# A change to a kernel

A Trainium2 kernel in Tile for eight cores. Each change is traced through the code before it is run; then its result is given, and at the end why.

## The inputs

From the reference program:

~~~python
kernel_name = 'mk_adj_preln_d1_adj_r2_12b02e'
~~~

The reference program's inputs, by name, type and shape, before any split over the cores:

~~~text
x: bfloat16 [8, 1024, 256]
adj: bfloat16 [8, 1024, 1024]
L0_gnn_W1: bfloat16 [512, 256]
L0_gnn_b1: bfloat16 [512]
L0_gnn_gamma: bfloat16 [512]
L0_gnn_beta: bfloat16 [512]
L0_gnn_W2: bfloat16 [256, 512]
L0_gnn_b2: bfloat16 [256]
~~~

## The kernel

This version passes the check below.

~~~python
from concourse import bass, mybir
import concourse.tile as tile
from concourse.masks import make_identity
from concourse.libnrt import get_dma_mask_from_physical, logical_to_physical_core_id, PhysicalAddress
F32 = mybir.dt.float32
BF16 = mybir.dt.bfloat16
I32 = mybir.dt.int32
ACT = mybir.ActivationFunctionType
OP = mybir.AluOpType
ENG = mybir.EngineType
MESH = ("core_a", "core_b", "hbm")
P = 128
KB = 8
D = 256
HID = 512
EPS = 1e-5
TINY = 1.1754944e-38
def input_shard_spec():
    return {"x": (MESH, None, None), "adj": (MESH, None, None)}
def kernel(tc, ins, outs):
    nc = tc.nc
    x, adj = ins["x"], ins["adj"]
    W1, b1 = ins["L0_gnn_W1"], ins["L0_gnn_b1"]
    gamma, beta = ins["L0_gnn_gamma"], ins["L0_gnn_beta"]
    W2, b2 = ins["L0_gnn_W2"], ins["L0_gnn_b2"]
    out = outs[0]
    out_v = out.rearrange("r (k p) d -> p r k d", p=P)
    pe, dve, act, pool = nc.tensor, nc.vector, nc.scalar, nc.gpsimd
    with (
        tc.sbuf_pool(name="sb", bufs=1) as sb,
        tc.sbuf_pool(name="wk", bufs=3) as wk,
        tc.psum_pool(name="ps", bufs=1) as ps,
    ):
        every = [sb.tile([P, 8, D], BF16, name=f"every{k}") for k in range(KB)]
        y = sb.tile([P, KB, D], BF16, name="y")
        x_sb = sb.tile([P, KB, D], BF16, name="x_sb")
        adj_sb = sb.tile([P, KB, 1024], BF16, name="adj_sb")
        x_v = x[0].rearrange("(k p) d -> p k d", p=P)
        adj_v = adj[0].rearrange("(k p) e -> p k e", p=P)
        b1_sb = sb.tile([4, P], BF16, name="b1_sb")
        gamma_b = sb.tile([P, HID], BF16, name="gamma_b")
        w2_sb = sb.tile([P, 2, HID], BF16, name="w2_sb")
        wrow = sb.tile([P, 1024], BF16, name="wrow")
        seed = sb.tile([P, HID], BF16, name="seed")
        sel = sb.tile([P, P], BF16, name="sel")
        hc = sb.tile([P, 2, D], F32, name="hc")
        beta_b = sb.tile([P, HID], BF16, name="beta_b")
        b2_b = sb.tile([P, D], BF16, name="b2_b")
        ident = sb.tile([P, P], BF16, name="ident")
        ones = sb.tile([P, 1], BF16, name="ones")
        epsc = sb.tile([P, 1], F32, name="epsc")
        junkw = sb.tile([P, 512], BF16, name="junkw")
        h_sb = sb.tile([P, KB, D + 8], BF16, name="h_sb")
        mv = sb.tile([P, KB, 2], F32, name="mv")
        rs = sb.tile([P, KB], F32, name="rs")
        nmr = sb.tile([P, KB], F32, name="nmr")
        H = sb.tile([P, KB, 1024], BF16, name="H")
        HT = sb.tile([P, KB, 1024], BF16, name="HT")
        deg = sb.tile([P, KB], F32, name="deg")
        Be = sb.tile([P, KB], F32, name="Be")
        m1 = sb.tile([P, KB, D], BF16, name="m1")
        Ds = sb.tile([P, KB], F32, name="Ds")
        Dr = sb.tile([P, KB], F32, name="Dr")
        Dn = sb.tile([P, KB], F32, name="Dn")
        Dnh = sb.tile([P, KB], BF16, name="Dnh")
        Dnb = sb.tile([P, 1024], F32, name="Dnb")
        dprod = sb.tile([P, KB, 1024], BF16, name="dprod")
        wmean = sb.tile([P, 2], F32, name="wmean")
        vec = sb.tile([P, 4], F32, name="vec")
        w1t = sb.tile([P, 2, HID], BF16, name="w1t")
        fold = sb.tile([P, 512], F32, name="fold")
        w2g = sb.tile([P, 2, HID], BF16, name="w2g")
        w2n = sb.tile([P, 2, HID], BF16, name="w2n")
        wsum = sb.tile([P, 2], F32, name="wsum")
        w2c = sb.tile([P, 4, D + 16], BF16, name="w2c")
        vprod = sb.tile([P, 2, HID], F32, name="vprod")
        vcol = sb.tile([P, 2], F32, name="vcol")
        v_dram = tc.dram_tile([D], F32, name="v_dram")
        v_b = sb.tile([P, D], F32, name="v_b")
        base = sb.tile([P, KB, D], F32, name="base")
        xb = sb.tile([P, KB, D], F32, name="xb")
        tT = sb.tile([P, 2, 1024], BF16, name="tT")
        rT = sb.tile([P, 4, 1024], BF16, name="rT")
        r2T = sb.tile([P, 4, 1024], BF16, name="r2T")
        xw2 = sb.tile([P, KB, D], BF16, name="xw2")
        mom = sb.tile([P, KB, 2], F32, name="mom")
        var = sb.tile([P, KB], F32, name="var")
        rstd = sb.tile([P, KB], F32, name="rstd")
        m2 = sb.tile([P, KB, D], BF16, name="m2")
        Hb = lambda k, e: H[:, k, e * P : (e + 1) * P]
        b1c = lambda hb: vec[:, hb : hb + 1]
        def acc(shape, name, dt=F32):
            return ps.tile(shape, dt, name=name, tag="acc", bufs=7)
        def side(shape, name, dt=F32):
            return ps.tile(shape, dt, name=name, tag="side", bufs=1)
        def load(eng, t, src):
            eng.dma_start(out=t, in_=src)
        def bn(k):
            st = wk.tile([P, 6], F32, name="bst")
            dve.bn_stats(st[:], x_sb[:, k, :])
            return st
        def aggr(k, st):
            dve.bn_aggr(mv[:, k, :], st[:])
        def root(lo, hi):
            act.activation(rs[:, lo:hi], mv[:, lo:hi, 1], ACT.Abs_reciprocal_sqrt, bias=epsc[:])
        def coef(lo, hi):
            dve.scalar_tensor_tensor(nmr[:, lo:hi], mv[:, lo:hi, 0], -1.0, rs[:, lo:hi], OP.mult, OP.mult)
        def center(k):
            dve.tensor_scalar(hc[:, k, :], x_sb[:, k, :], mv[:, k, 0:1], None, OP.subtract)
        def norm_centered(k):
            act.activation(h_sb[:, k, 0:D], hc[:, k, :], ACT.Relu, scale=rs[:, k : k + 1])
        def norm_act(k):
            act.activation(h_sb[:, k, 0:D], x_sb[:, k, :], ACT.Relu, bias=nmr[:, k : k + 1], scale=rs[:, k : k + 1])
        def compare(k):
            dve.tensor_scalar(H[:, k, :], adj_sb[:, k, :], 0.0, None, OP.not_equal)
        def gamma_bcast():
            dve.stream_shuffle(gamma_b[:].bitcast(I32), seed[:].bitcast(I32), [0] * 32)
        wbs = {}
        def wrow_mm(i, lo, hi):
            if lo == 0:
                wbs[i] = (acc if i else side)([P, 512], "wbs")
            pe.matmul(wbs[i][:, lo:hi], lhsT=sel[:], rhs=adj_sb[:, 0, i * 512 + lo : i * 512 + hi], start=True, stop=True)
        def wrow_out(i):
            act.copy(wrow[:, i * 512 : (i + 1) * 512], wbs[i][:])
        def transpose_load(g):
            c, e = g // 2 * 512, g % 2 * 4
            nc.sync.dma_start_transpose(out=HT[:, e : e + 4, c : c + 512], in_=adj[0, c : c + 512, e * P : (e + 4) * P])
        def transpose_compare(g, i=None):
            c = g // 2 * 512
            for e in [g % 2 * 4 + 2 * j for j in range(2) if i is None or i == j]:
                dve.tensor_scalar(HT[:, e : e + 2, c : c + 512], HT[:, e : e + 2, c : c + 512], 0.0, None, OP.not_equal)
        sps = {}
        def s_row(k, es=range(KB)):
            for e in es:
                if k == 0:
                    sps[e] = (side if e == KB - 1 else acc)([P, D + 1], "sp")
                pe.matmul(sps[e][:], lhsT=Hb(k, e), rhs=h_sb[:, k, 0 : D + 1], start=k == 0, stop=k == KB - 1)
        def s_scale(lo, hi):
            for e in range(lo, hi):
                dve.tensor_scalar(deg[:, e : e + 1], sps[e][:, D : D + 1], 1.0, None, OP.max)
            dve.reciprocal(Be[:, lo:hi], deg[:, lo:hi])
        def s_out(e):
            if e < 7:
                act.activation(m1[:, e, :], sps[e][:, 0:D], ACT.Copy, scale=Be[:, e : e + 1])
            else:
                dve.tensor_scalar(m1[:, e, :], sps[e][:, 0:D], Be[:, e : e + 1], None, OP.mult)
        def d_row(k):
            dve.scalar_tensor_tensor(dprod[:, k, :], H[:, k, :], 1.0, wrow[:], OP.mult, OP.mult, accum_out=Ds[:, k : k + 1])
        def d_prod(eng, k):
            eng.tensor_tensor(dprod[:, k, :], H[:, k, :], wrow[:], OP.mult)
        def d_fold(k):
            pool.tensor_tensor(fold[:], dprod[:, k, 0:512], dprod[:, k, 512:1024], OP.add)
            pool.tensor_tensor(fold[:, 0:D], fold[:, 0:D], fold[:, D : 2 * D], OP.add)
        def d_sum(k):
            act.activation(dprod[:, k, :], dprod[:, k, :], ACT.Copy, accum_out=Ds[:, k : k + 1])
        def dn(ch):
            ks = slice(ch * 4, ch * 4 + 4)
            dve.tensor_scalar(Dr[:, ks], Ds[:, ks], TINY, None, OP.max)
            dve.reciprocal(Dr[:, ks], Dr[:, ks])
            dve.scalar_tensor_tensor(Dnh[:, ks], Ds[:, ks], 0.0, Dr[:, ks], OP.is_gt, OP.mult)
            dve.scalar_tensor_tensor(Dn[:, ks], Ds[:, ks], 0.0, Dr[:, ks], OP.is_gt, OP.mult)
        tps = {}
        def t_mm(ch, db, lo, hi):
            if lo == 0:
                tps[ch, db] = acc([P, 512], "tps")
            for e in range(lo, hi):
                pe.matmul(tps[ch, db][:], lhsT=m1[:, e, db * P : (db + 1) * P], rhs=HT[:, e, ch * 512 : (ch + 1) * 512], start=e == 0, stop=e == KB - 1)
        def t_out(ch, db):
            cs = slice(ch * 512, (ch + 1) * 512)
            dve.tensor_tensor(tT[:, db, cs], tps[ch, db][:], Dnb[:, cs], OP.mult)
        def dn_row(ch):
            dps = side([P, 512], "dps")
            for j in range(4):
                k = ch * 4 + j
                pe.matmul(dps[:, j * P : (j + 1) * P], lhsT=Dnh[:, k : k + 1].to_broadcast([P, P]), rhs=ident[:], start=j == 0, stop=j == 3)
            act.copy(Dnb[:, ch * 512 : (ch + 1) * 512], dps[:])
        rps = {}
        def r_mm(ch, hb, db):
            if db == 0:
                rps[hb] = acc([P, 512], "rps")
            pe.matmul(rps[hb][:], lhsT=w1t[:, db, hb * P : (hb + 1) * P], rhs=tT[:, db, ch * 512 : (ch + 1) * 512], start=db == 0, stop=db == 1)
        def r_out(ch, hb):
            cs = slice(ch * 512, (ch + 1) * 512)
            act.activation(rT[:, hb, cs], rps[hb][:], ACT.Relu, bias=b1c(hb))
            dve.tensor_tensor(r2T[:, hb, cs], rT[:, hb, cs], rT[:, hb, cs], OP.mult)
        xps = {}
        def xw2_mm(k, lo=0, hi=D + 1):
            if lo == 0:
                xps[k] = (side if k == 7 else acc)([P, D + 2], "xps")
            for hb in range(4):
                pe.matmul(xps[k][:, lo:hi], lhsT=rT[:, hb, k * P : (k + 1) * P], rhs=w2c[:, hb, lo:hi], start=lo == 0 and hb == 0, stop=False)
        def r2_halve(ch):
            cs = slice(ch * 512, (ch + 1) * 512)
            dve.tensor_tensor(r2T[:, 0:2, cs], r2T[:, 0:2, cs], r2T[:, 2:4, cs], OP.add)
        def r2_sum(ch):
            cs = slice(ch * 512, (ch + 1) * 512)
            dve.tensor_tensor(r2T[:, 0, cs], r2T[:, 0, cs], r2T[:, 1, cs], OP.add)
        def xw2_ssq(k):
            pe.matmul(xps[k][:, D + 1 : D + 2], lhsT=r2T[:, 0, k * P : (k + 1) * P], rhs=ones[:], start=False, stop=True)
            dve.tensor_copy(mom[:, k, :], xps[k][:, D : D + 2])
        def norms(ch, between=lambda: None):
            ks = slice(ch * 4, ch * 4 + 4)
            dve.tensor_tensor(var[:, ks], mom[:, ks, 0], mom[:, ks, 0], OP.mult)
            between()
            dve.tensor_tensor(var[:, ks], mom[:, ks, 1], var[:, ks], OP.subtract)
            dve.tensor_scalar(var[:, ks], var[:, ks], 0.0, None, OP.max)
            act.activation(rstd[:, ks], var[:, ks], ACT.Abs_reciprocal_sqrt, bias=epsc[:])
        def xw2_out(k):
            if k % 2 == 0:
                act.activation(xw2[:, k, :], xps[k][:, 0:D], ACT.Copy, scale=rstd[:, k : k + 1])
            else:
                dve.tensor_scalar(xw2[:, k, :], xps[k][:, 0:D], rstd[:, k : k + 1], None, OP.mult)
        mps = {}
        def m_mm(e, lo, hi):
            if lo == 0:
                mps[e] = acc([P, D], "mps")
            for k in range(lo, hi):
                pe.matmul(mps[e][:], lhsT=Hb(k, e), rhs=xw2[:, k, :], start=k == 0, stop=k == KB - 1)
        def m_out(e):
            dve.scalar_tensor_tensor(m2[:, e, :], mps[e][:], Be[:, e : e + 1], v_b[:], OP.mult, OP.add)
        with tc.manual_schedule(engines={ENG.SP, ENG.PE, ENG.DVE, ENG.Activation, ENG.Pool}):
            row = lambda v: v.rearrange("(o d) -> o d", o=1)
            pool.memset(seed[:], 0.0)
            load(nc.sync, x_sb[:, 0:2, :], x_v[:, 0:2, :])
            xl = lambda k: load(nc.sync, x_sb[:, k : k + 2, :], x_v[:, k : k + 2, :])
            al = lambda k: load(nc.sync, adj_sb[:, k, :], adj_v[:, k, :])
            al(0)
            xl(2)
            al(1)
            xl(4)
            al(2)
            al(3)
            al(4)
            xl(6)
            al(5)
            al(6)
            load(nc.sync, seed[0:P:32, :], row(gamma).to_broadcast([4, HID]))
            al(7)
            for g in range(3):
                transpose_load(g)
            transpose_load(3)
            load(nc.sync, w2_sb[:], W2.rearrange("(a p) d -> p a d", p=P))
            nc.sync.dma_start_transpose(out=w1t[:], in_=W1[:, :])
            load(nc.sync, beta_b[:], row(beta).to_broadcast([P, HID]))
            load(nc.sync, b2_b[:], row(b2).to_broadcast([P, D]))
            dve.memset(junkw[:], 0.0)
            dve.memset(epsc[:], EPS)
            act.activation(rstd[:, 0:1], epsc[:], ACT.Abs_reciprocal_sqrt, bias=epsc[:])
            load(nc.scalar, b1_sb[:], b1.rearrange("(a p) -> a p", p=P))
            pool.memset(sel[:], 0.0)
            pool.memset(sel[0:1, :], 1.0)
            make_identity(nc, ident[:])
            pool.memset(h_sb[:, :, D : D + 1], 1.0)
            pool.memset(ones[:], 1.0 / HID)
            pool.memset(w2c[:, :, D : D + 1], 1.0 / HID)
            def warm(n):
                wps = side([P, 512], "wps")
                for i in range(n):
                    pe.matmul(wps[:], lhsT=junkw[:, 0:P], rhs=junkw[:], start=True, stop=True)
            warm(6)
            wrow_mm(0, 0, 512)
            wrow_mm(1, 0, 256)
            vps = acc([P, 4], "vps", BF16)
            pe.transpose(vps[:], b1_sb[:], ident[0:4, 0:4])
            aggr(0, bn(0))
            root(0, 1)
            center(0)
            compare(0)
            norm_centered(0)
            wrow_out(0)
            act.copy(vec[:], vps[:])
            st = [None, bn(1), bn(2)]
            aggr(1, st[1])
            aggr(2, st[2])
            root(1, 3)
            center(1)
            norm_centered(1)
            compare(1)
            coef(2, 3)
            norm_act(2)
            most = (0, 1, 2, 3, 4, 5, 7)
            s_row(0, most)
            wrow_mm(1, 256, 512)
            s_row(1, most)
            st3 = bn(3)
            aggr(3, st3)
            root(3, 4)
            wrow_out(1)
            compare(2)
            s_row(2, most)
            for k in range(3):
                s_row(k, (6,))
            st4 = bn(4)
            coef(3, 4)
            aggr(4, st4)
            norm_act(3)
            root(4, 5)
            compare(3)
            s_row(3)
            st5 = bn(5)
            coef(4, 5)
            norm_act(4)
            aggr(5, st5)
            root(5, 6)
            compare(4)
            s_row(4)
            st6 = bn(6)
            aggr(6, st6)
            coef(5, 6)
            norm_act(5)
            compare(5)
            root(6, 7)
            s_row(5)
            st7 = bn(7)
            aggr(7, st7)
            coef(6, 7)
            root(7, 8)
            norm_act(6)
            compare(6)
            coef(7, 8)
            norm_act(7)
            compare(7)
            d_prod(dve, 1)
            gamma_bcast()
            for es in (range(4), range(4, KB)):
                s_row(6, es)
                s_row(7, es)
            d_prod(pool, 0)
            d_sum(0)
            for k in range(4, KB):
                d_prod(pool, k)
            d_fold(7)
            s_scale(0, 2)
            s_scale(2, 4)
            transpose_compare(0, 0)
            transpose_compare(0, 1)
            s_scale(4, 8)
            d_prod(dve, 2)
            for e in range(7):
                s_out(e)
            transpose_compare(1)
            s_out(7)
            d_row(3)
            d_sum(1)
            d_sum(2)
            transpose_compare(2)
            def w2_scale(eng, a):
                eng.tensor_tensor(w2g[:, a, :], w2_sb[:, a, :], gamma_b[:], OP.mult)
            def w2_sum(a):
                act.activation(w2g[:, a, :], w2g[:, a, :], ACT.Copy, accum_out=wsum[:, a : a + 1])
            dn(0)
            def w2_center(a):
                dve.tensor_scalar(w2n[:, a, :], w2g[:, a, :], wmean[:, a : a + 1], None, OP.subtract)
                nc.sync.dma_start_transpose(out=w2c[:, :, a * P : (a + 1) * P], in_=w2n[:, a, :])
            d_sum(4)
            d_sum(5)
            transpose_compare(3)
            w2_scale(dve, 0)
            w2_scale(pool, 1)
            for e in range(4):
                t_mm(0, 0, e, e + 1)
                t_mm(0, 1, e, e + 1)
            t_mm(0, 0, 4, 8)
            t_mm(0, 1, 4, 8)
            t_mm(1, 0, 0, 4)
            dn_row(0)
            t_mm(1, 1, 0, 4)
            d_sum(6)
            act.activation(fold[:, 0:D], fold[:, 0:D], ACT.Copy, accum_out=Ds[:, 7:8])
            w2_sum(0)
            w2_sum(1)
            t_out(0, 0)
            t_out(0, 1)
            dn(1)
            dve.tensor_scalar(wmean[:], wsum[:], 1.0 / HID, None, OP.mult)
            w2_center(0)
            w2_center(1)
            t_mm(1, 0, 4, 8)
            t_mm(1, 1, 4, 8)
            pool.tensor_tensor(vprod[:], w2_sb[:], beta_b[:].unsqueeze(1).to_broadcast([P, 2, HID]), OP.mult)
            dn_row(1)
            t_out(1, 0)
            t_out(1, 1)
            for hb in range(4):
                r_mm(0, hb, 0)
                r_mm(0, hb, 1)
                r_out(0, hb)
            r2_halve(0)
            r2_sum(0)
            for hbs in ((0, 1), (2, 3)):
                for db in range(2):
                    for hb in hbs:
                        r_mm(1, hb, db)
                for hb in hbs:
                    r_out(1, hb)
            for a in range(2):
                act.activation(vprod[:, a, :], vprod[:, a, :], ACT.Copy, accum_out=vcol[:, a : a + 1])
            nc.sync.dma_start(out=v_dram[:].rearrange("(a p) -> p a", p=P), in_=vcol[:])
            nc.sync.dma_start(out=v_b[:], in_=row(v_dram).to_broadcast([P, D]))
            r2_halve(1)
            pool.tensor_tensor(xb[:], x_sb[:], b2_b[:].unsqueeze(1).to_broadcast([P, KB, D]), OP.add)
            pool.tensor_tensor(base[:], xb[:], h_sb[:, :, 0:D], OP.add)
            for k in range(3):
                xw2_mm(k, 0, P)
            for k in range(3):
                xw2_mm(k, P, D + 1)
                xw2_ssq(k)
            xw2_mm(3)
            xw2_ssq(3)
            norms(0, lambda: r2_sum(1))
            for k in range(4):
                xw2_out(k)
            for k in range(4, KB):
                xw2_mm(k)
            for k in range(4, KB):
                xw2_ssq(k)
            norms(1)
            for k in range(4, KB):
                xw2_out(k)
            for lo in (0, 2):
                for e in range(4):
                    m_mm(e, lo, lo + 2)
            for e in range(4):
                m_mm(e, 4, 8)
                m_out(e)
            for e in range(4, KB):
                m_mm(e, 0, KB)
                m_out(e)
            for k in range(KB):
                yps = acc([P, D], "yps")
                for e in range(KB):
                    pe.matmul(yps[:], lhsT=HT[:, e, k * P : (k + 1) * P], rhs=m2[:, e, :], start=e == 0, stop=e == KB - 1)
                dve.scalar_tensor_tensor(y[:, k, :], yps[:], Dn[:, k : k + 1], base[:, k, :], OP.mult, OP.add)
        sems = [(0, 1), (2, 3)] + [(k + 2, k + 2) for k in range(2, KB)]
        with tc.collective(replica_groups=[list(range(8))], shared_outs=[t[:] for t in every], sems=KB + 2) as cc:
            for arm in tc.SwitchCoreId([ENG.Pool, ENG.SP], n=256):
                rank = arm.logical % 8
                src = int(arm) % 128
                dst = logical_to_physical_core_id(arm.logical - rank, arm.node_id_4, trn_type="TRN2")
                if rank == 0:
                    cc.wait_entry_barrier(synchronizes=[t[:] for t in every])
                    def sent(r):
                        other = logical_to_physical_core_id(arm.logical + r, arm.node_id_4, trn_type="TRN2")
                        return get_dma_mask_from_physical(other, dst).bit_count()
                    def own(lo, hi):
                        nc.sync.dma_start(out=out_v[:, 0, lo:hi, :], in_=y[:, lo:hi, :])
                    def others(r0, r1, k):
                        inc = sum(sent(r) for r in range(r0, r1))
                        cc.wait_inc(cc.sems[sems[k][r0 // 4]], inc, acquire=[every[k][:, r0:r1, :]])
                        nc.sync.dma_start(out=out_v[:, r0:r1, k, :], in_=every[k][:, r0:r1, :])
                    own(0, 1)
                    own(1, 2)
                    others(1, 4, 0)
                    others(4, 8, 0)
                    others(1, 4, 1)
                    others(4, 8, 1)
                    own(2, 4)
                    for k in range(2, KB - 1):
                        others(1, 8, k)
                    own(4, 8)
                    others(1, 8, KB - 1)
                else:
                    pa = PhysicalAddress.from_phys(dst, node_id=arm.node_id_4)
                    mask = get_dma_mask_from_physical(src, dst)
                    for k in range(KB):
                        cc.remote_dma(
                            every[k][:, rank, :], y[:, k, :], remote_sem=cc.sems[sems[k][rank // 4]],
                            pid=pa.pnc, routing_id=pa.rid, dma_engine_mask=mask,
                        )
~~~

## The check

Each version is built for the chip and then run in the instruction-level simulator with its race detector on. The run must end, and the outputs must be finite and agree with the reference within bounds. A version can fail by a data race, a semaphore race, a deadlock, NaN or inf, wrong values, a read of memory that it has not written, or a refusal by the build. The simulator fills memory that was never written with NaN and refuses most reads of bytes that still belong to an earlier tile. Tile gives a tile its slot at its first write; tiles of one tag take their slots in the order in which the code first writes them, while other ready work may be reordered; a deadlock over slots is found when the kernel is built.

## Change 1, to the kernel above

~~~diff
--- before.py
+++ after.py
@@ -83,7 +83,6 @@
         rT = sb.tile([P, 4, 1024], BF16, name="rT")
         r2T = sb.tile([P, 4, 1024], BF16, name="r2T")
         xw2 = sb.tile([P, KB, D], BF16, name="xw2")
-        mom = sb.tile([P, KB, 2], F32, name="mom")
         var = sb.tile([P, KB], F32, name="var")
         rstd = sb.tile([P, KB], F32, name="rstd")
         m2 = sb.tile([P, KB, D], BF16, name="m2")
@@ -197,13 +196,11 @@
             dve.tensor_tensor(r2T[:, 0, cs], r2T[:, 0, cs], r2T[:, 1, cs], OP.add)
         def xw2_ssq(k):
             pe.matmul(xps[k][:, D + 1 : D + 2], lhsT=r2T[:, 0, k * P : (k + 1) * P], rhs=ones[:], start=False, stop=True)
-            dve.tensor_copy(mom[:, k, :], xps[k][:, D : D + 2])
-        def norms(ch, between=lambda: None):
+            mean = xps[k][:, D : D + 1]
+            dve.scalar_tensor_tensor(var[:, k : k + 1], mean, mean, xps[k][:, D + 1 : D + 2], OP.mult, OP.subtract)
+        def norms(ch):
             ks = slice(ch * 4, ch * 4 + 4)
-            dve.tensor_tensor(var[:, ks], mom[:, ks, 0], mom[:, ks, 0], OP.mult)
-            between()
-            dve.tensor_tensor(var[:, ks], mom[:, ks, 1], var[:, ks], OP.subtract)
-            dve.tensor_scalar(var[:, ks], var[:, ks], 0.0, None, OP.max)
+            dve.tensor_scalar(var[:, ks], var[:, ks], -1.0, 0.0, OP.mult, OP.max)
             act.activation(rstd[:, ks], var[:, ks], ACT.Abs_reciprocal_sqrt, bias=epsc[:])
         def xw2_out(k):
             if k % 2 == 0:
@@ -407,7 +404,8 @@
                 xw2_ssq(k)
             xw2_mm(3)
             xw2_ssq(3)
-            norms(0, lambda: r2_sum(1))
+            norms(0)
+            r2_sum(1)
             for k in range(4):
                 xw2_out(k)
             for k in range(4, KB):
~~~

### Trace

1. The diff, hunk by hunk.
 - Hunk 1 drops the SBUF tile `mom` ([P, 8, 2] F32, 64 bytes per partition).
 - Hunk 2, in `xw2_ssq`, replaces the copy of two PSUM columns into `mom` with one `scalar_tensor_tensor`. It reads `xps[k]` columns 256 and 257 and writes `var[:, k : k + 1]`.
 - Hunk 2, in `norms`, drops the `between` parameter. One `tensor_scalar` with -1.0/mult and 0.0/max replaces three DVE operations on `var[:, ks]`.
 - Hunk 3 calls `norms(0)` and then `r2_sum(1)`, instead of placing `r2_sum(1)` inside `norms`.
 - Tags, semaphores, collectives and the `xps` shapes are unchanged.

2. Is `mom` still read anywhere? Its uses were the copy in `xw2_ssq` and the two `tensor_tensor` lines in `norms`, and all three are gone. `norms(1)` passes no second argument, so the new signature fits both calls. Removing the tile shrinks SBUF by 64 bytes per partition. Nothing dangles here.

3. Is the new arithmetic right? Column D of `w2c` holds 1/HID, so `xps[k][:, 256]` is the mean of `rT` over 512 hidden units. `ones` is also 1/HID, so column 257 is the mean of the squares. With faithful reads the new line gives mean*mean - ssq, which is minus the variance. `norms` then computes max(-1.0 * var, 0.0), the same clamped variance as before. For k = 0, column 0 of `var` is written; for k = 3, column 3; for k = 7, column 7. `norms(0)` reads 0:4 after k = 0..3, and `norms(1)` reads 4:8 after k = 4..7. Every column has a writer before its first read, and the sign is consistent.

4. Does moving `r2_sum(1)` break a reader? It adds `r2T[:, 1, 512:1024]` into `r2T[:, 0, 512:1024]`. Its input comes from `r2_halve(1)`, issued earlier on DVE. Its readers are `xw2_ssq(4)` to `xw2_ssq(7)`, printed after the `xw2_out` loop for k = 0..3. The sum still precedes all four in the code, so the dependency is recorded. The earlier `xw2_ssq(0..3)` read columns 0:512 of the same tile, outside the written range. That question closes.

5. Can slots of tag `acc` form a cycle? `xw2_out(0)` to `xw2_out(3)` release `xps[0..3]`, and each needs `rstd`, written by ACT after the DVE clamp in `norms(0)`. That clamp needs only `var`, written by the four new DVE instructions, each waiting for one PE matmul already issued. `xps[4..6]` take three more slots of seven, and `xps[7]` uses `side`. With `r2_sum(1)` after the clamp, DVE still reaches it without waiting on a later `xps`. No cycle comes from the new order.

6. Are bank accesses ordered? `xps[k]` is [P, 258] F32, 1032 bytes, inside one 2 KiB bank. The ssq matmul writes column 257 with `start=False`, and the DVE reads that tile next. It is a recorded read after write, and `xw2_out` reads the bank later, as before. The same-engine write then read of `var` is also a recorded dependency, for which Tile emits the wait. No unordered pair appears.

7. Are the operands of the new instruction legal for VectorE? The printed line is `dve.scalar_tensor_tensor(var[:, k : k + 1], mean, mean, xps[k][:, D + 1 : D + 2], OP.mult, OP.subtract)`. By the argument order used in `m_out`, in0 is the first `mean`, the scalar is the second `mean`, and in1 is column 257. All three sit in PSUM. The Trainium skill's page on PSUM states that a VectorE instruction may take at most one tensor input from PSUM, and that pointer scalars do not count. The scalar `mean` is therefore exempt, but in0 and in1 remain, which makes two.

8. Does the width of one column change that? in1 is the second tensor stream of a scalar-tensor-tensor instruction even at [P, 1]; only the pointer position is exempt. The page's other exceptions are two match-value instruction pairs, which do not apply. The old code met the limit: `tensor_copy` has one PSUM input, and its successors read `mom` and `var` in SBUF. `m_out` and the final `y` line each have a single PSUM tensor input. The limit is broken at k = 0 and on each of the eight calls, on every schedule.

9. What follows if the instruction is nonetheless executed? The same page says the second PSUM input is read as zeros, with no error reported. Then `var` becomes mean*mean for k = 0, the clamp turns -mean*mean into 0, and `rstd` becomes 1/sqrt(1e-5), about 316. `xw2` would be scaled by about 316 for all rows: finite but wrong. NaN would not arise, since `epsc` keeps the root away from zero.

10. Weighing: slots, order, coverage and sign hold, so the only fault is the pair of PSUM tensor inputs in `xw2_ssq`, certain on every schedule. It is a fixed property of the instruction's operands, visible at build time. The most likely forecast is a refusal when the kernel is built, as an operand combination the engine does not allow. If no printed check catches it, wrong values as in step 9 come next. The printed lines do not show the builder's own check, so some doubt stays between those two.

Verdict before the run: the build refuses it (chance of passing: 10 in 100).

### Result

The version was refused by the build.

~~~text
ValueError: I-530: both tensor inputs of this Vector instruction are in PSUM, and the engine takes the second as zeros. Copy one of them to SBUF first
I-530 was traced at kernel.py:254
~~~

## Trying a fix

Steps 7 and 8 found this fault: I-530 names both tensor inputs of one Vector instruction, which are the first `mean` (column 256) and `xps[k]` column 257 in `xw2_ssq`. A repair has to leave one PSUM tensor input; `tensor_scalar` takes column 257 as a pointer scalar.

~~~diff
--- before.py
+++ after.py
@@ -198,5 +198,5 @@
             pe.matmul(xps[k][:, D + 1 : D + 2], lhsT=r2T[:, 0, k * P : (k + 1) * P], rhs=ones[:], start=False, stop=True)
             mean = xps[k][:, D : D + 1]
-            dve.scalar_tensor_tensor(var[:, k : k + 1], mean, mean, xps[k][:, D + 1 : D + 2], OP.mult, OP.subtract)
+            dve.tensor_scalar(var[:, k : k + 1], mean, mean, xps[k][:, D + 1 : D + 2], OP.mult, OP.subtract)
         def norms(ch):
             ks = slice(ch * 4, ch * 4 + 4)
~~~

The only tensor input is now column 256; both pointer scalars are [P, 1] and F32, so their dtypes agree. The result is still mean * mean minus the mean square, whose sign `norms` turns. The new risk is that the kernel nowhere else uses a second pointer scalar or one in PSUM, so the builder could refuse that form. Slots, space and order stay as traced, which makes a pass likely. Chance of passing: 87 in 100.

The patched version passed the check.

The run confirms that the builder accepts both pointer scalars in PSUM and that the values, race and slot checks hold; the patched version was not run on a chip. The patch cures the fault: one PSUM tensor input remains. It adds no instruction and no order, and gives up no part of the change. Copying `mean` into `var[:, k : k + 1]` first and using that copy as in0 is another place to mend, at one more instruction per call.

## Why change 1 failed

At most one tensor input of a VectorE instruction may lie in PSUM, and pointer scalars do not count; the rule comes from the Trainium skill's PSUM page, and the builder enforces it. Before the change, `dve.tensor_copy(mom[:, k, :], xps[k][:, D : D + 2])` kept to it with one PSUM input, and the later arithmetic read `mom` and `var` in SBUF. No program existed for the refused version.

The trace in hindsight. The forecast was right. Steps 7 and 8 decided it, and they hold: they separated the exempt pointer scalar from the two tensor streams and counted them on each of the eight calls. The result settles the doubt left in step 10 between a refusal and wrong values: the builder checks this. That choice rested partly on a guess about the builder. Step 9's values were not run. The closures on sign, on columns of `var`, on `r2_sum(1)` and on slots fit the patched version, which keeps the output columns, the operators and the order, and passes.

To carry over. When a change fuses a PSUM evacuation with the arithmetic after it on VectorE, count the tensor inputs that lie in PSUM: at most one is allowed, even for [P, 1] operands, while operands in pointer-scalar positions do not count.
